# A change to a kernel

A Trainium2 kernel in raw Bass. Each change is traced through the code before it is run; then its result is given, and at the end why.

## The inputs

From the reference program:

~~~python
kernel_name = 'mk_sandwich_d2_jaxref_r8_e1bb50'
~~~

The reference program's inputs, by name, type and shape:

~~~text
L0_attn_data: float32 [2, 1024, 128]
L0_attn_W_qkv: float32 [128, 3072]
L0_attn_b_qkv: float32 [3072]
L0_attn_W_out: float32 [1024, 128]
L0_attn_b_out: float32 [128]
L0_ffn_enc_W: float32 [128, 256]
L0_ffn_enc_b: float32 [256]
L0_ffn_s2c_W: float32 [256, 64]
L0_ffn_s2c_b: float32 [64]
L0_ffn_rW1: float32 [64, 64]
L0_ffn_rb1: float32 [64]
L0_ffn_rW2: float32 [64, 8]
L0_ffn_rb2: float32 [8]
L0_ffn_We1: float32 [8, 64, 128]
L0_ffn_be1: float32 [8, 128]
L0_ffn_We2: float32 [8, 128, 64]
L0_ffn_be2: float32 [8, 64]
L0_ffn_c2s_W: float32 [64, 256]
L0_ffn_c2s_b: float32 [256]
L0_ffn_dec_W: float32 [256, 128]
L0_ffn_dec_b: float32 [128]
L0_ffn_ln_g: float32 [128]
L0_ffn_ln_b: float32 [128]
L1_attn_w_qkv: float32 [384, 128]
L1_attn_b_qkv: float32 [384]
L1_attn_w_o: float32 [128, 128]
L1_attn_b_o: float32 [128]
L1_ffn_Wr: float32 [128, 8]
L1_ffn_W1: float32 [8, 128, 512]
L1_ffn_b1: float32 [8, 512]
L1_ffn_W2: float32 [8, 512, 128]
L1_ffn_b2: float32 [8, 128]
~~~

## The kernel

This version passes the check below. Parts that the changes do not touch are left out, as marked.

~~~python
from contextlib import ExitStack
import concourse.bass as bass
from concourse import mybir
F32 = mybir.dt.float32
F32R = mybir.dt.float32r
BF16 = mybir.dt.bfloat16
ALU = mybir.AluOpType
ACT = mybir.ActivationFunctionType
X = mybir.AxisListType.X
P = 128
EPS = 1e-5
BANK = 512
TILES = BANK // P
# ... lines 14 to 24 left out
def wait(eng, sem, value):
    if not (isinstance(value, int) and value <= 0):
        eng.wait_ge(sem, value)
class Chain:
    def __init__(self, eng, sem, before=0):
        self.eng, self.sem, self.before, self.n = eng, sem, before, 0
    def link(self, ins):
        ins.then_inc(self.sem, 1)
        self.n += 1
        self.eng.wait_ge(self.sem, self.before + self.n)
def embed(nc, m, s):
    with ExitStack() as ctx:
        stats = ctx.enter_context(nc.sbuf_tensor("em_stats", [P, TILES, 6], F32))
        mv = ctx.enter_context(nc.sbuf_tensor("em_mv", [P, 4, TILES, 2], F32))
        rstd = ctx.enter_context(nc.sbuf_tensor("em_rstd", [P, 4, TILES], F32))
        xn = ctx.enter_context(nc.sbuf_tensor("em_xn", [P, 4, TILES, P], F32))
        turned = [ctx.enter_context(nc.psum_tensor(f"em_turned{c}", [P, BANK], F32)) for c in range(4)]
# ... lines 42 to 102 left out
def attention(nc, m, s):
    with ExitStack() as ctx:
        def sb(name, shape, dt=F32):
            return ctx.enter_context(nc.sbuf_tensor(name, shape, dt))
# ... lines 107 to 226 left out
        def _(pe):
# ... lines 228 to 232 left out
            def project_qk(u, what, c, p, n):
# ... lines 234 to 239 left out
                nc.tensor.matmul(out[:, :], w_lo[:, j, :], m.xT_hi[:, cols], start=False, stop=True
                                 ).then_inc(s["shared_full"][u.bank(what, c)], 1)
            def project_v(u, j, n):
                out = take(u, "v", j)
                for t in range(TILES):
                    tok = n * 1024 + (j * TILES + t) * P
                    last = nc.tensor.matmul(out[:, t * P:(t + 1) * P], m.xT[:, tok:tok + P], w_v[:, :],
                                            start=True, stop=True)
                last.then_inc(s["shared_full"][u.bank("v", j)], 1)
            def find_maxima(u, slot, place, p, n):
# ... lines 250 to 258 left out
                nc.tensor.matmul(out[:, :], q_both[n][h][:, qt * P:(qt + 1) * P], k_hi[n][h][:, C[kc]],
                                 start=True, stop=True).then_inc(s["shared_full"][u.bank("max", i)], 1)
            def shift_row(u, h, c, p, n):
# ... lines 262 to 268 left out
                last.then_inc(s["shared_full"][u.bank(f"row{h}", c)], 1)
            def score(p, n, kt, h, prepared, between):
# ... lines 271 to 273 left out
                wait(pe, s["exp_done"][h], (p * 2 + n) * 8 + kt)
                for part, (w, q, start) in enumerate(((k_hi, q_both, True), (k_lo, q_shift, False))):
# ... lines 276 to 278 left out
                    if part == 1:
                        last.then_inc(s["scores_ready"][h], 1)
                    between(h * 2 + part)
            def weigh(p, n, kt, between):
                for h in range(2):
                    pe.wait_ge(s["exp_done"][h], (p * 2 + n) * 8 + kt + 1)
                if kt == 0:
                    wait(pe, s["raw_out_ready"], p * 2 + n)
                for c in range(2):
                    for h in range(2):
                        last = nc.tensor.matmul(pv[HALF[h], C[c]], v[n][:, kt, HALF[h]],
                                                probs[h][:, kt % RING, C[c]], start=kt == 0, stop=kt == 7)
                    if c == 1:
                        last.then_inc(s["weighed"], 1)
                    between(4 + 2 * c)
                    between(5 + 2 * c)
            def sum_rows(u, p, n):
                for h in range(2):
                    pe.wait_ge(s["keys_added"][h], (p * 2 + n + 1) * 7)
                for c in range(2):
# ... lines 299 to 302 left out
                    last.then_inc(s["shared_full"][u.bank("sum", c)], 1)
            def project_out(u, p, n):
                pe.wait_ge(s["w_out_loaded"], p * 16 + 16)
                pe.wait_ge(s["normalised"], p * 2 + n + 1)
                for c in range(2):
                    out = take(u, "proj", c)
                    nc.tensor.matmul(out[:, :], w_out[:, :], heads_out[:, C[c]], start=True, stop=True
                                     ).then_inc(s["shared_full"][u.bank("proj", c)], 1)
# ... lines 311 to 363 left out
        def _(act):
            def got(u, *name):
                act.wait_ge(s["shared_full"][u.bank(*name)], u.earlier(*name) + 1)
# ... lines 367 to 375 left out
            def shift_rows(u, h, n):
                r = SHIFT_ROW[h]
                for c in range(2):
                    ps = got(u, f"row{h}", c)
                    nc.scalar.copy(q_shift[n][h][r:r + 1, C[c]], ps[r:r + 1, :]
                                   ).then_inc(s["shared_free"][u.bank(f"row{h}", c)], 1)
            def fetch_sums(u, p, n):
                wait(act, s["sum_cols_ready"], (p * 2 + n) * 32)
                for c in range(2):
                    ps = got(u, "sum", c)
                    nc.scalar.copy(row_sum[:, C[c]], ps[:, :]).then_inc(s["shared_free"][u.bank("sum", c)], 1)
            def exponentials(p, n, kt, first):
                st = p * 2 + n
                for h in range(2):
                    act.wait_ge(s["scores_ready"][h], st * 8 + kt + 1)
                    if kt >= RING or not first:
                        act.wait_ge(s["weighed"], st * 8 + kt - RING + 1)
                        act.wait_ge(s["keys_added"][h], st * 7 + (max(kt - RING, 1) if kt >= RING else kt + RING - 7))
                    nc.scalar.activation(probs[h][:, kt % RING, :], scores[h][:, :], ACT.Exp,
                                         scale=HD ** -0.5).then_inc(s["exp_done"][h], 1)
            def fetch_out(p, n):
                st = p * 2 + n
                act.wait_ge(s["weighed"], st * 8 + 8)
                wait(act, s["normalised"], st)
# ... lines 400 to 432 left out
        def _(dve):
            def got(u, *name):
                dve.wait_ge(s["shared_full"][u.bank(*name)], u.earlier(*name) + 1)
                return shared[u.bank(*name)]
            def done(u, *name):
                dve.wait_ge(s["shared_free"][u.bank(*name)], u.earlier(*name) + 1)
            def remainders(u, what, p, n):
                j = "qk".index(what)
                for c in range(2):
# ... lines 442 to 448 left out
                    last.then_inc(s["shared_free"][u.bank(what, c)], 1)
            def values(u, n):
                bias = b_v[:, :].unsqueeze(1).broadcast_to([P, TILES, P])
                for j in range(2):
                    ps = got(u, "v", j)
                    nc.vector.tensor_tensor(v[n][:, j * TILES:(j + 1) * TILES, :],
                                            ps[:, :].rearrange("p (t d) -> p t d", t=TILES), bias, ALU.add
                                            ).then_inc(s["shared_free"][u.bank("v", j)], 1)
            def find_maxima(u, slot):
                for i in MAXIMA[slot]:
                    h, qt, kc = i // 16, i % 16 // 2, i % 2
                    ps = got(u, "max", i)
                    nc.vector.tensor_reduce(maxima[:, h, qt, kc:kc + 1], ps[:, :], X, ALU.max
                                            ).then_inc(s["shared_free"][u.bank("max", i)], 1)
# ... lines 463 to 467 left out
            def invert(p, n):
                st = p * 2 + n
                dve.wait_ge(s["sum_cols_ready"], st * 32 + 32)
                wait(dve, s["inv_stored"], st * 16)
# ... lines 472 to 478 left out
            def add_projection(u, n):
                for c in range(2):
                    ps = got(u, "proj", c)
                    y = m.yT[:, n * 1024 + c * BANK:n * 1024 + (c + 1) * BANK]
                    nc.vector.tensor_tensor(y, ps[:, :], y, ALU.add).then_inc(s["shared_free"][u.bank("proj", c)], 1)
# ... lines 484 to 512 left out
            nc.vector.memset(m.yT[:, :], 0.0).then_inc(s["yT_clear"], 1)
# ... lines 514 to 531 left out
        def _(pool):
# ... lines 533 to 544 left out
            def step(p, n, first=False):
                st = p * 2 + n
                for kt in range(1, 8):
                    for h in range(2):
                        pool.wait_ge(s["exp_done"][h], st * 8 + kt + 1)
# ... lines 550 to 553 left out
                        else:
                            pool.wait_ge(s["keys_added"][h], st * 7 + kt - 1)
                            a = key_sum[n][h][:, :]
                        nc.gpsimd.tensor_tensor(key_sum[n][h][:, :], a, probs[h][:, kt % RING, :], ALU.add
                                                ).then_inc(s["keys_added"][h], 1)
# ... lines 559 to 563 left out
class Norms:
# ... lines 565 to 568 left out
    def norm(self, src, out):
        nc, dve = self.nc, self.chain.eng
        nc.vector.memset(self.carrier[:, :], 0.0)
        for t, tile in enumerate(src):
            last = nc.vector.bn_stats(self.stats[:, t, :], tile)
        self.chain.link(last)
        nc.vector.memset(self.carrier[:, :], 0.0)
        for t in range(len(src)):
            last = nc.vector.bn_aggr(self.mv[:, t, :], self.stats[:, t, :])
        last.then_inc(self.var_ready, 1)
        self.done = self.done + 1
        dve.wait_ge(self.root_ready, self.done)
        self.chain.link(nc.vector.reciprocal(self.rstd[:, :], self.rstd[:, :]))
        made = []
        for t, tile in enumerate(src):
            made.append(nc.vector.tensor_scalar(out[:, t, :], tile, self.mv[:, t, 0:1], self.rstd[:, t:t + 1],
                                                ALU.subtract, ALU.mult))
        return made[TILES - 1::TILES]
# ... lines 587 to 593 left out
def pick_two(nc, ch, t, logits, bias, rank, weights_wanted, weights_ready, value):
# ... lines 595 to 603 left out
    def choose(values, best, chosen):
        ch.link(nc.vector.tensor_reduce(best[:, :], values, X, ALU.max))
        ch.link(nc.vector.tensor_tensor(t.score[:, :, :], values, wide(best), ALU.is_equal))
        ch.link(nc.vector.tensor_tensor(t.score[:, :, :], t.score[:, :, :], ranks, ALU.mult))
        ch.link(nc.vector.tensor_reduce(t.first[:, :], t.score[:, :, :], X, ALU.max))
        ch.link(nc.vector.tensor_tensor(chosen[:, :, :], t.score[:, :, :], wide(t.first), ALU.is_equal))
    choose(t.logit[:, :, :], t.best1, t.chosen1)
    ch.link(nc.vector.scalar_tensor_tensor(out=t.rest[:, :, :], in0=t.chosen1[:, :, :], scalar=LEAST,
                                           in1=t.logit[:, :, :], op0=ALU.mult, op1=ALU.add))
# ... lines 613 to 615 left out
    ch.link(nc.vector.tensor_tensor(t.chosen1[:, :, :], t.chosen1[:, :, :], wide(t.weight1), ALU.mult))
    ch.link(nc.vector.tensor_tensor(t.chosen2[:, :, :], t.chosen2[:, :, :], wide(t.weight2), ALU.mult))
    return nc.vector.tensor_tensor(t.gates[:, :, :], t.chosen1[:, :, :], t.chosen2[:, :, :], ALU.add)
def weigh_two(nc, act, t, weights_wanted, weights_ready, value):
    act.wait_ge(weights_wanted, value)
    nc.scalar.activation(t.weight1[:, :], t.gap[:, :], ACT.Sigmoid)
    nc.scalar.activation(t.weight2[:, :], t.gap[:, :], ACT.Sigmoid, scale=-1.0).then_inc(weights_ready, 1)
def tiles_of(a):
    return [a[:, t, :] for t in range(a.shape[1])]
# ... lines 625 to 630 left out
        sb(f"{name}_{what}", [P, tiles]) for what in ("best1", "best2", "first", "gap", "weight1", "weight2"))
    return g
# ... lines 633 to 640 stand in the diff
    w.r1_raw, w.e1_raw = sb("r1_raw", [P, M0]), sb("e1_raw", [P, EXPERTS, P])
    w.r2, w.e2 = sb("r2", [M0, EXPERTS]), sb("e2", [P, EXPERTS, M0])
# ... lines 643 to 651 left out
def load_ffn0_weights(sp, m, s):
    w = m.ffn0
    def load(dst, src):
        sp.dma_start(dst, src).then_inc(s["f0_loaded"], 16)
# ... lines 656 to 678 left out
def ffn0(nc, m, s):
    with ExitStack() as ctx:
        def sb(name, shape, dt=F32):
            return ctx.enter_context(nc.sbuf_tensor(name, shape, dt))
# ... lines 683 to 687 left out
        post = sb("post", [P, 2 * TILES, P])
        xn = sb("xn", [P, 2 * TILES, P])
        xT_hi, xT_lo = m.xT_hi, m.xT_lo
# ... lines 691 to 697 stand in the diff
        g = [gating_buffers(sb, f"g0_{p}", 2 * TILES) for p in range(2)]
        mixed = [sb(f"mixed0_{p}", [P, PAIR]) for p in range(2)]
        gate_rows = [sb(f"gate_rows{p}", [P, EXPERTS // 2, PAIR]) for p in range(2)]
        gates_dram = nc.dram_tensor("gates", [2, EXPERTS, PAIR], F32, kind="Internal").ap()
        hidden = [[sb(f"hidden0_{c}{j}", [P, BANK]) for j in range(2)] for c in range(2)]
        part = [m.yT[:, c * BANK:(c + 1) * BANK] for c in range(2)]
        def pb(name):
            return ctx.enter_context(nc.psum_tensor(name, [P, BANK], F32))
        turned = [pb(f"turned0_{c}") for c in range(2)]
        narrow = [pb(f"narrow0_{c}") for c in range(2)]
        hid = [pb(f"hid0_{c}") for c in range(2)]
# ... lines 709 to 714 stand in the diff
        ROWS = [slice(0, TILES), slice(TILES, 2 * TILES)]
        HALF = [slice(0, M0), slice(M0, P)]
        block = ctx.enter_context(nc.Block())
        @block.sync
        def _(sp):
# ... lines 720 to 722 left out
            for p in range(2):
                sp.wait_ge(s["f0_gates_T"], p * 2 + 2)
                sp.dma_start(gates_dram[p], gates_T[:, :]).then_inc(s["f0_gates_stored"], 16)
                sp.wait_ge(s["f0_gates_stored"], p * 16 + 16)
                for e in range(EXPERTS):
                    sp.dma_start(gate_rows[p][HALF[e % 2], e // 2, :], gates_dram[p, e].partition_broadcast(M0)
                                 ).then_inc(s["f0_rows"][e // 2], 16)
        @block.gpsimd
        def _(pool):
            nc.gpsimd.memset(e1_lo[M0:P, :, :].bitcast(F32), 0.0)
            nc.gpsimd.memset(r1_lo[M0:P, :].bitcast(F32), 0.0).then_inc(s["f0_split"], 1)
            pool.wait_ge(s["f0_split"], 1)
            pool.wait_ge(s["f0_w_hi"], 1)
            for n, (lo, raw, hi) in enumerate(((enc_lo[:, :], w.enc_raw[:, :], enc_hi[:, :]),
                                               (r1_lo[0:M0, :], w.r1_raw[0:M0, :], r1_hi[0:M0, :]),
                                               (e1_lo[0:M0, :, :], w.e1_raw[0:M0, :, :], e1_hi[0:M0, :, :]))):
                nc.gpsimd.tensor_tensor(lo, raw, hi.bitcast(F32), ALU.subtract).then_inc(s["f0_split"], 1)
                if n < 2:
# ... lines 741 to 762 stand in the diff
                            pe.wait_ge(s["f0_xT_hi"], p * 2 + 2)
                        pe.wait_ge(s["f0_split"], 4)
                        for j in range(2):
                            cols, out = slice(j * P, (j + 1) * P), WIDE_FRONT[c][j][:, :]
                            nc.tensor.matmul(out, enc_hi[:, cols], xT_hi[:, COLS[c]], start=True, stop=False)
# ... lines 768 to 787 stand in the diff
                            j = c * TILES + t
# ... lines 789 to 813 stand in the diff
                            tok = c * BANK + t * P
                            for j in range(2):
# ... lines 816 to 826 stand in the diff
                                         ).then_inc(s["f0_q"], 1)
                    for c in range(2):
                        if c == 1:
                            pe.wait_ge(s["f0_qT"], p * 2 + 2)
                        for t in range(TILES):
                            tok = c * BANK + t * P
                            last = nc.tensor.matmul(WIDE_BACK[c][t // 2][:, (t % 2) * 256:(t % 2) * 256 + 256],
                                                    xT2[:, tok:tok + P],
# ... lines 835 to 838 left out
            def expert_hidden(p, k):
                c = k % 2
                for j in range(2):
                    e = k // 2 * 2 + j
                    wait(pe, s["f0_hidden"], (p * STEPS0 + k - 1) * 2 + j + 1)
                    nc.tensor.matmul(hid[j][:, :], e1_hi[:, e, :], cont[p][:, COLS[c]], start=True, stop=False)
                    nc.tensor.matmul(hid[j][:, :], e1_lo[:, e, :], cont[p][:, COLS[c]], start=False, stop=True
                                     ).then_inc(s["f0_hidden_sum"], 1)
            def expert_out(p, k):
                c = k % 2
                pe.wait_ge(s["f0_hidden"], (p * STEPS0 + k) * 2 + 2)
                wait(pe, s["f0_part"], p * STEPS0 + k - 1)
                for j in range(2):
# ... lines 852 to 927 stand in the diff
                        nc.scalar.activation(m.qT[:, tok:tok + BANK], narrow[c][:, :], ACT.Identity,
                                             bias=w.q_b[:, 0:1]).then_inc(s["f0_qT"], 1)
            def relu(p, k):
                c = k % 2
                for j in range(2):
                    e = k // 2 * 2 + j
                    act.wait_ge(s["f0_hidden_sum"], (p * STEPS0 + k) * 2 + j + 1)
# ... lines 935 to 958 stand in the diff
            norms = Norms(nc, ch, m.carrier, s["f0_var"], s["f0_root"], m.eps, stats, mv, rstd, 0)
            def x_of(p):
# ... lines 961 to 1011 stand in the diff
                            tile = p * 2 * TILES + 4 * c + 2 * j
                            nc.vector.tensor_tensor(m.kv[:, tile:tile + 2, :],
                                                    WIDE_BACK[c][j][:, :].rearrange("p (t d) -> p t d", t=2),
                                                    w.kv_b[:, :].unsqueeze(1).broadcast_to([P, 2, 2 * P]), ALU.add
                                                    ).then_inc(s["f0_kv_read"], 1)
            def weigh(p, k):
                c, pair = k % 2, k // 2
                dve.wait_ge(s["f0_eout"], p * STEPS0 + k + 1)
                dve.wait_ge(s["f0_rows"][pair], p * 32 + 32)
                to = part[c][:, :] if pair else mixed[p][:, COLS[c]]
                nc.vector.scalar_tensor_tensor(out=to, in0=eout[c][:, :], scalar=w.e2_b[:, pair:pair + 1],
                                               in1=gate_rows[p][:, pair, COLS[c]], op0=ALU.add, op1=ALU.mult
                                               ).then_inc(s["f0_part"], 1)
                if pair:
                    dve.wait_ge(s["f0_part"], p * STEPS0 + k + 1)
                    ins = nc.vector.tensor_tensor(mixed[p][:, COLS[c]], mixed[p][:, COLS[c]], part[c][:, :], ALU.add)
                    if pair < EXPERTS // 2 - 1:
# ... lines 1029 to 1049 stand in the diff
def linear_attention(nc, m, s):
    with ExitStack() as ctx:
# ... lines 1052 to 1056 left out
        turned = ctx.enter_context(nc.psum_tensor("wo_turned", [P, P], F32))
# ... lines 1058 to 1064 left out
        def _(pe):
# ... lines 1066 to 1071 left out
            nc.tensor.transpose(turned[:, :], w_ordered[:, :], m.ident[:, :]).then_inc(s["wo_turned"], 1)
# ... lines 1073 to 1102 left out
FRONT_LINKS = NORMS1 * 2 + GATE_LINKS + 3
EXPERT_LINKS = EXPERTS
TAIL_LINKS = 3
def ffn1(nc, m, s):
    with ExitStack() as ctx:
        def sb(name, shape, dt=F32):
            return ctx.enter_context(nc.sbuf_tensor(name, shape, dt))
# ... lines 1110 to 1115 left out
        post = sb("post1", [P, TILES, P])
        xn = sb("xn1", [P, TILES, P])
# ... lines 1118 to 1126 left out
        def pb(name, shape):
            return ctx.enter_context(nc.psum_tensor(name, shape, F32))
# ... lines 1129 to 1131 left out
        eout = [pb(f"eout1_{b}", [P, BANK]) for b in range(2)]
        turned_t = turned[:, :].rearrange("p (t d) -> p t d", t=TILES)
# ... lines 1134 to 1148 left out
        def _(pool):
            for dst, src in ((bo[:, :], m.inputs["b_o1"].partition_broadcast(P)), (wr[:, :], m.inputs["Wr"]), (b2[:, :], m.inputs["b2"])):
                pool.dma_start(dst, src).then_inc(s["f1_small_loaded"], 16)
# ... lines 1152 to 1157 left out
        def _(pe):
# ... lines 1159 to 1165 left out
            def turn_x(i):
# ... lines 1167 to 1170 left out
            def route(i):
# ... lines 1172 to 1175 left out
            def turn_gates(i):
# ... lines 1177 to 1186 left out
            def expert_hidden(i, k):
                e, c = k // HC, k % HC
                if k >= 4 or not (isinstance(i, int) and i == 0):
                    pe.wait_ge(s["f1_hidden"], i * STEPS + (k - 3))
                cols = slice(c * P, (c + 1) * P)
                nc.tensor.matmul(hid[c][:, :], w1_hi[:, e, cols], chunk_cols(m.xT_hi, i), start=True, stop=False)
                nc.tensor.matmul(hid[c][:, :], w1_hi[:, e, cols], chunk_cols(m.xT_lo, i), start=False, stop=False)
                nc.tensor.matmul(hid[c][:, :], w1_lo[:, e, cols], chunk_cols(m.xT_hi, i), start=False, stop=True
                                 ).then_inc(s["f1_hidden_sum"], 1)
            def expert_out(i, k):
                e, c = k // HC, k % HC
                pe.wait_ge(s["f1_hidden"], i * STEPS + (k + 1))
                if c == 0 and (e >= 2 or not (isinstance(i, int) and i == 0)):
                    pe.wait_ge(s["f1_part"], i * EXPERTS + (e - 1))
                for t in range(TILES):
                    last = nc.tensor.matmul(eout_t[e % 2][:, t, :], hidden[c][:, t * P:(t + 1) * P],
                                            m.w2[:, e, c, :], start=c == 0 and t == 0, stop=c == HC - 1,
                                            skip_group_check=True)
                last.then_inc(s["f1_eout"], 1)
            def experts(i, last=False):
                for k in range(STEPS):
                    e, c = k // HC, k % HC
                    if isinstance(i, int) and i == 0 and c == 0:
                        pe.wait_ge(s["w1_split"], e + 1)
                    if not last:
                        if (e, c) == (2, 0):
                            pe.wait_ge(s["f1_biased"], i + 1)
                            attended(i + 1)
                        if (e, c) == (5, 0):
                            turn_x(i + 1)
                        if (e, c) == (6, 0):
                            route(i + 1)
                    expert_hidden(i, k)
                    if k == 0:
                        turn_gates(i)
                    if k == 2:
                        bias(i)
                    if k >= 2:
                        expert_out(i, k - 2)
                for k in (STEPS - 2, STEPS - 1):
                    expert_out(i, k)
# ... lines 1228 to 1236 left out
        def _(act):
# ... lines 1238 to 1250 left out
            def experts(i, first=False, last=False):
                norms = norms_of(NORMS1 if first else i * (NORMS1 + 1) + (NORMS1 - 1))
                for k in range(STEPS):
                    e, c = k // HC, k % HC
                    act.wait_ge(s["f1_hidden_sum"], i * STEPS + (k + 1))
                    if k >= HC or not first:
                        act.wait_ge(s["f1_eout"], i * STEPS + (k - HC + 1))
                    nc.scalar.activation(hidden[c][:, :], hid[c][:, :], ACT.Gelu, bias=b1[:, e, c:c + 1]
                                         ).then_inc(s["f1_hidden"], 1)
                    if k == 0:
                        take_gates(i)
                    if k == 1 and not first:
                        norms.root(act)
                    if last:
                        continue
                    if (e, c) == (1, 3):
                        take_q(i + 1)
                    if (e, c) in ((2, 3), (3, 3)):
                        norms.root(act)
                    if (e, c) == (5, 0):
                        take_x(i + 1)
                    if (e, c) == (6, 3):
                        weigh_two(nc, act, g, s["f1_gap"], s["f1_weights"], i + 2)
# ... lines 1274 to 1277 left out
            norms = norms_of(0)
# ... lines 1279 to 1289 left out
        def _(dve):
            def norms_of(ch, before):
                return Norms(nc, ch, m.carrier, s["f1_var"], s["f1_root"], m.eps, stats, mv, rstd, before)
            def x_of(i):
                return m.x[:, bass.ts(i, TILES), :]
# ... lines 1295 to 1302 left out
            def normalise(i, norms):
                norms.norm(x_tiles(i), xn)[-1].then_inc(s["f1_xn"], 1)
# ... lines 1305 to 1313 left out
            def tail(i, before):
                ch = Chain(dve, s["f1_tail"], i * TAIL_LINKS)
                norms = norms_of(ch, before)
                ch.link(norms.norm(tiles_of(mixed), final)[-1])
                nc.vector.tensor_tensor(x_of(i), x_of(i), final[:, :, :], ALU.add).then_inc(s["f1_x_out"], 1)
                assert ch.n == TAIL_LINKS, (ch.n, TAIL_LINKS)
            def experts(i, first=False, last=False):
# ... lines 1321 to 1327 left out
                front = None if last else Chain(dve, s["f1_front"], (i + 1) * FRONT_LINKS)
                norms = norms_of(front, norms_before)
                for e in range(EXPERTS):
                    gate = gates[:, :, e:e + 1].broadcast_to([P, TILES, P])
                    dve.wait_ge(s["f1_eout"], i * STEPS + (e + 1) * HC)
                    nc.vector.tensor_tensor(part[:, :, :], eout_t[e % 2], gate, ALU.mult).then_inc(s["f1_part"], 1)
# ... lines 1334 to 1353 left out
            front = Chain(dve, s["f1_front"])
            norms = norms_of(front, 0)
            add_attention(0, front, norms)
            normalise(0, norms)
            split_x(0)
            find_gates(0, front)
            experts(0, first=True)
            with dve.Fori(1, CHUNKS - 1) as i:
                experts(i)
            experts(CHUNKS - 1, last=True)
# ... lines 1364 to 1375 left out
f0_dec f0_dec_sum f0_decoded f0_dve f0_enc f0_enc2 f0_eout f0_gap f0_gates f0_gates_T f0_gates_stored
f0_gates_turned f0_hidden f0_hidden_sum f0_kv f0_kv_read f0_loaded f0_logits f0_mixed f0_part f0_q f0_qT
f0_root f0_router f0_spikes f0_spikes2 f0_split f0_tanh f0_var f0_w_hi f0_weights f0_x2_turned f0_xT2 f0_xT_hi
f0_xT_lo f0_x_turned f0_xn f0_xn2 f0_y_turned f1_attended f1_bias f1_biased f1_dve f1_eout f1_front f1_gap
f1_gates f1_gates_T f1_gates_turned f1_hidden f1_hidden_sum f1_loaded f1_logits f1_part f1_qT f1_root
f1_small_loaded f1_tail f1_var f1_weights f1_xT_hi f1_xT_lo f1_x_out f1_x_turned f1_xn filled ident0
ident_ready inv_stored inv_sum_ready inverted leading_copied leading_ready mix_ready mixed1 neg_max_ready
normalised pair_loaded qkv_T_ready qkv_turned rank_ready raw_out_ready same_head stored sum_cols_ready
vk_masked vk_summed w1_hi_ready w1_loaded w1_split w_hi_ready w_out_loaded w_split weighed wo_loaded
wo_ordered wo_ready wo_turned yT_clear
""".split()
SEMAPHORE_LISTS = {'x_loaded': 4, 'shared_free': 2, 'shared_full': 2, 'exp_done': 2, 'scores_ready': 2, 'keys_added': 2, 'f0_rows': 4}
def build(nc, inputs, out):
    m = Buffers()
    m.inputs = inputs
    m.out_tiles = out.rearrange("n (t p) d -> p (n t) d", p=P)
    with ExitStack() as ctx:
        def sb(name, shape, dt=F32):
            return ctx.enter_context(nc.sbuf_tensor(name, shape, dt))
        ctx.enter_context(nc.allow_non_contiguous_dma(reason="biases as columns"))
        s = {name: ctx.enter_context(nc.semaphore(name)) for name in SEMAPHORES}
        for name, count in SEMAPHORE_LISTS.items():
# ... lines 1398 to 1402 left out
        m.yT = sb("yT", [P, 2048])
        m.qT = m.xT
        m.ident, m.ident_bf = sb("ident", [P, P]), sb("ident_bf", [P, P], BF16)
# ... lines 1406 to 1431 left out
~~~

## The check

Each version is built for the chip and then run in the instruction-level simulator with its race detector on. The run must end, and the outputs must be finite and agree with the reference within bounds. A version can fail by a data race, a semaphore race, a deadlock, NaN or inf, wrong values, a read of memory that it has not written, or a refusal by the build. The simulator fills memory that was never written with NaN and refuses most reads of bytes that still belong to an earlier tile.

## Change 1, to the kernel above

~~~diff
--- before.py
+++ after.py
@@ -633,8 +633,17 @@
 M0, H0 = 64, 256
 PAIR = 2 * BANK
 STEPS0 = EXPERTS
-FRONT = {"norm_y": 0, "norm_x": 2, "turn_x": 4, "encode": 4, "condense": 5, "route": 6, "gate": 6, "turn_gates": 7}
-BACK = {"spread": 0, "decode": 1, "norm": 2, "affine": 3, "norm_again": 4, "norm_x": 6, "turn_x": 7, "attend": 7}
+FFN0_ORDER = [
+    ("norm_y", 0), ("norm_x", 0), ("turn_x", 0), ("norm_y", 1), ("encode", 0), ("condense", 0), ("norm_x", 1),
+    ("route", 0), ("gate", 0), ("turn_gates", 0),
+    ("turn_x", 1), ("encode", 1), ("experts", 0, 0), ("condense", 1), ("experts", 0, 1), ("experts", 0, 2),
+    ("route", 1), ("experts", 0, 3), ("gate", 1), ("experts", 0, 4), ("turn_gates", 1), ("experts", 0, 5),
+    ("experts", 0, 6), ("experts", 0, 7),
+    ("experts", 1, 0), ("spread", 0), ("experts", 1, 1), ("decode", 0), ("experts", 1, 2), ("experts", 1, 3),
+    ("norm", 0), ("experts", 1, 4), ("affine", 0), ("experts", 1, 5), ("experts", 1, 6), ("norm_again", 0),
+    ("experts", 1, 7),
+    ("spread", 1), ("decode", 1), ("norm_x_again", 0), ("turn_x_again", 0), ("norm", 1), ("attend", 0), ("affine", 1),
+    ("norm_again", 1), ("norm_x_again", 1), ("turn_x_again", 1), ("attend", 1)]
 def ffn0_weights(nc, m, sb):
     w = m.ffn0 = Buffers()
     w.enc_raw, w.s2c = sb("enc_raw", [P, H0]), sb("s2c", [P, 2, M0])
@@ -691,7 +700,8 @@
         spikes = sb("spikes", [P, 2, PAIR])
         router = sb("router", [M0, PAIR])
         gates_T = sb("gates_T", [EXPERTS, PAIR])
-        decoded = sb("decoded", [P, 2 * TILES, P])
+        decoded = [sb("decoded", [P, 2 * TILES, P]),
+                   m.yT[:, PAIR:2 * PAIR].rearrange("p (t d) -> p t d", t=2 * TILES)]
         xT2 = spikes[:, 0, :]
         stats, mv, rstd = sb("stats0", [P, 2 * TILES, 6]), sb("mv0", [P, 2 * TILES, 2]), sb("rstd0", [P, 2 * TILES])
         cont = [sb(f"cont{p}", [P, PAIR], F32R) for p in range(2)]
@@ -709,6 +719,7 @@
         eout = [pb(f"eout0_{c}") for c in range(2)]
         turned_t = [a[:, :].rearrange("p (t d) -> p t d", t=TILES) for a in turned]
         logits = turned[0][:, 0:2 * TILES * EXPERTS].rearrange("p (t e) -> p t e", t=2 * TILES)
+        TURNED_Y = [turned_t, [a[:, :].rearrange("p (t d) -> p t d", t=TILES) for a in eout]]
         WIDE_FRONT = [narrow, turned]
         WIDE_BACK = [turned, narrow]
         COLS = [slice(0, BANK), slice(BANK, PAIR)]
@@ -741,22 +752,21 @@
                     pool.wait_ge(s["f0_split"], n + 2)
         @block.tensor
         def _(pe):
-            def turn(c, src):
+            def turn(out, src):
                 for t in range(TILES):
-                    last = nc.tensor.transpose(turned_t[c][:, t, :], src(t), m.ident[:, :])
+                    last = nc.tensor.transpose(out[:, t, :], src(t), m.ident[:, :])
                 return last
-            def front(p, place):
-                if place == FRONT["norm_y"]:
-                    if p:
-                        pe.wait_ge(s["f0_gates_T"], p * 2)
+            def front(piece, p):
+                if piece == "norm_y":
                     for c in range(2):
                         tok = p * PAIR + c * BANK
-                        turn(c, lambda t: m.yT[:, tok + t * P:tok + (t + 1) * P]).then_inc(s["f0_y_turned"], 1)
-                if place == FRONT["turn_x"]:
+                        turn(TURNED_Y[p][c], lambda t: m.yT[:, tok + t * P:tok + (t + 1) * P]).then_inc(s["f0_y_turned"], 1)
+                if piece == "turn_x":
+                    wait(pe, s["f0_gates_T"], p * 2)
                     for c in range(2):
                         pe.wait_ge(s["f0_xn"], p * 2 + c + 1)
-                        turn(c, lambda t: xn[:, c * TILES + t, :]).then_inc(s["f0_x_turned"], 1)
-                if place == FRONT["encode"]:
+                        turn(turned_t[c], lambda t: xn[:, c * TILES + t, :]).then_inc(s["f0_x_turned"], 1)
+                if piece == "encode":
                     for c in range(2):
                         pe.wait_ge(s["f0_xT_lo"], p * 2 + c + 1)
                         if c == 1:
@@ -768,20 +778,20 @@
                             nc.tensor.matmul(out, enc_hi[:, cols], xT_lo[:, COLS[c]], start=False, stop=False)
                             nc.tensor.matmul(out, enc_lo[:, cols], xT_hi[:, COLS[c]], start=False, stop=True
                                              ).then_inc(s["f0_enc"], 1)
-                if place == FRONT["condense"]:
+                if piece == "condense":
                     for c in range(2):
                         for j in range(2):
                             pe.wait_ge(s["f0_spikes"], p * 4 + 2 * c + 2)
                             last = nc.tensor.matmul(narrow[c][0:M0, :], w.s2c[:, j, :], spikes[:, j, COLS[c]],
                                                     start=j == 0, stop=j == 1)
                         last.then_inc(s["f0_cont"], 1)
-                if place == FRONT["route"]:
+                if piece == "route":
                     for c in range(2):
                         pe.wait_ge(s["f0_cont_lo"], p * 2 + c + 1)
                         nc.tensor.matmul(narrow[c][0:M0, :], r1_hi[:, :], cont[p][:, COLS[c]], start=True, stop=False)
                         nc.tensor.matmul(narrow[c][0:M0, :], r1_lo[:, :], cont[p][:, COLS[c]], start=False, stop=True
                                          ).then_inc(s["f0_router"], 1)
-                if place == FRONT["gate"]:
+                if piece == "gate":
                     for c in range(2):
                         pe.wait_ge(s["f0_tanh"], p * 2 + c + 1)
                         for t in range(TILES):
@@ -789,25 +799,23 @@
                             last = nc.tensor.matmul(logits[:, j, :], router[:, j * P:(j + 1) * P], w.r2[:, :],
                                                     start=True, stop=True)
                     last.then_inc(s["f0_logits"], 1)
-                if place == FRONT["turn_gates"]:
+                if piece == "turn_gates":
                     pe.wait_ge(s["f0_gates"], p + 1)
                     for c in range(2):
                         for t in range(TILES):
                             last = nc.tensor.transpose(turned[c][0:EXPERTS, t * P:(t + 1) * P],
                                                        g[p].gates[:, c * TILES + t, :], m.ident[:, :])
                         last.then_inc(s["f0_gates_turned"], 1)
-            def back(p, place):
-                if place == BACK["spread"]:
+            def back(piece, p):
+                if piece == "spread":
                     pe.wait_ge(s["f0_gates_T"], 4)
-                    if p:
-                        pe.wait_ge(s["f0_kv_read"], p * 4)
-                        pe.wait_ge(s["f0_qT"], p * 2)
+                    wait(pe, s["f0_dec_sum"], p * 2)
                     for c in range(2):
                         pe.wait_ge(s["f0_mixed"], p * 2 + c + 1)
                         for j in range(2):
                             nc.tensor.matmul(WIDE_BACK[c][j][:, :], w.c2s[:, j * P:(j + 1) * P], mixed[p][:, COLS[c]],
                                              start=True, stop=True).then_inc(s["f0_enc2"], 1)
-                if place == BACK["decode"]:
+                if piece == "decode":
                     for c in range(2):
                         pe.wait_ge(s["f0_spikes2"], p * 4 + 2 * c + 2)
                         for t in range(TILES):
@@ -816,11 +824,13 @@
                                 last = nc.tensor.matmul(turned_t[c][:, t, :], spikes[:, j, tok:tok + P],
                                                         w.dec[:, j, :], start=j == 0, stop=j == 1)
                         last.then_inc(s["f0_dec"], 1)
-                if place == BACK["turn_x"]:
+                if piece == "turn_x_again":
+                    pe.wait_ge(s["f0_dec_sum"], 4)
+                    wait(pe, s["f0_kv_read"], p * 4)
                     for c in range(2):
                         pe.wait_ge(s["f0_xn2"], p * 2 + c + 1)
-                        turn(c, lambda t: xn[:, c * TILES + t, :]).then_inc(s["f0_x2_turned"], 1)
-                if place == BACK["attend"]:
+                        turn(turned_t[c], lambda t: xn[:, c * TILES + t, :]).then_inc(s["f0_x2_turned"], 1)
+                if piece == "attend":
                     for c in range(2):
                         pe.wait_ge(s["f0_xT2"], p * 2 + c + 1)
                         nc.tensor.matmul(narrow[c][:, :], qkv_T[:, 0, :], xT2[:, COLS[c]], start=True, stop=True
@@ -852,76 +862,74 @@
                     last = nc.tensor.matmul(eout[c][HALF[j], :], w.e2[:, k // 2 * 2 + j, :], hidden[c][j][:, :],
                                             start=True, stop=True)
                 last.then_inc(s["f0_eout"], 1)
-            def experts(p, beside, other):
-                expert_hidden(p, 0)
-                for k in range(STEPS0):
-                    if k + 1 < STEPS0:
-                        expert_hidden(p, k + 1)
-                    expert_out(p, k)
-                    beside(other, k)
+            def experts(p, k):
+                if k == 0:
+                    expert_hidden(p, 0)
+                if k + 1 < STEPS0:
+                    expert_hidden(p, k + 1)
+                expert_out(p, k)
             pe.wait_ge(s["f0_loaded"], 16 * FFN0_LOADS)
             for c in range(3):
                 last = nc.tensor.transpose(hid[0][:, c * P:(c + 1) * P], w.qkv_raw[:, c, :], m.ident[:, :])
             last.then_inc(s["qkv_turned"], 1)
-            for k in range(STEPS0):
-                front(0, k)
             pe.wait_ge(s["qkv_T_ready"], 1)
-            experts(0, front, 1)
-            experts(1, back, 0)
-            for k in range(STEPS0):
-                back(1, k)
+            for piece, p, *k in FFN0_ORDER:
+                if piece == "experts":
+                    experts(p, *k)
+                front(piece, p)
+                back(piece, p)
         @block.scalar
         def _(act):
             norms = Norms(nc, None, m.carrier, s["f0_var"], s["f0_root"], m.eps, stats, mv, rstd, 0)
-            def front(p, place):
-                if place == FRONT["norm_y"] or place == FRONT["norm_x"]:
+            def front(piece, p):
+                if piece in ("norm_y", "norm_x"):
                     norms.root(act)
-                if place == FRONT["turn_x"]:
+                if piece == "turn_x":
                     for c in range(2):
                         act.wait_ge(s["f0_x_turned"], p * 2 + c + 1)
                         nc.scalar.copy(xT_hi[:, COLS[c]], turned[c][:, :]).then_inc(s["f0_xT_hi"], 1)
-                if place == FRONT["encode"]:
+                if piece == "encode":
                     for c in range(2):
                         for j in range(2):
                             act.wait_ge(s["f0_enc"], p * 4 + 2 * c + j + 1)
                             nc.scalar.activation(spikes[:, j, COLS[c]], WIDE_FRONT[c][j][:, :], ACT.Sigmoid,
                                                  bias=w.enc_b[:, j:j + 1]).then_inc(s["f0_spikes"], 1)
-                if place == FRONT["condense"]:
+                if piece == "condense":
                     for c in range(2):
                         act.wait_ge(s["f0_cont"], p * 2 + c + 1)
                         nc.scalar.activation(cont[p][0:M0, COLS[c]], narrow[c][0:M0, :], ACT.Identity,
                                              bias=w.s2c_b[:, 0:1]).then_inc(s["f0_cont_hi"], 1)
-                if place == FRONT["route"]:
+                if piece == "route":
                     for c in range(2):
                         act.wait_ge(s["f0_router"], p * 2 + c + 1)
                         nc.scalar.activation(router[:, COLS[c]], narrow[c][0:M0, :], ACT.Tanh, bias=w.r1_b[:, 0:1]
                                              ).then_inc(s["f0_tanh"], 1)
-                if place == FRONT["gate"]:
+                if piece == "gate":
                     weigh_two(nc, act, g[p], s["f0_gap"], s["f0_weights"], p + 1)
-                if place == FRONT["turn_gates"]:
+                if piece == "turn_gates":
                     wait(act, s["f0_gates_stored"], p * 16)
                     for c in range(2):
                         act.wait_ge(s["f0_gates_turned"], p * 2 + c + 1)
                         nc.scalar.copy(gates_T[:, COLS[c]], turned[c][0:EXPERTS, :]).then_inc(s["f0_gates_T"], 1)
-            def back(p, place):
-                if place == BACK["spread"]:
+            def back(piece, p):
+                if piece == "spread":
                     for c in range(2):
                         for j in range(2):
                             act.wait_ge(s["f0_enc2"], p * 4 + 2 * c + j + 1)
                             nc.scalar.activation(spikes[:, j, COLS[c]], WIDE_BACK[c][j][:, :], ACT.Sigmoid,
                                                  bias=w.c2s_b[:, j:j + 1]).then_inc(s["f0_spikes2"], 1)
-                if place == BACK["decode"]:
+                if piece == "decode":
                     for c in range(2):
                         act.wait_ge(s["f0_dec_sum"], p * 2 + c + 1)
-                        nc.scalar.activation(decoded[:, ROWS[c], :], decoded[:, ROWS[c], :], ACT.Sigmoid
+                        nc.scalar.activation(decoded[p][:, ROWS[c], :], decoded[p][:, ROWS[c], :], ACT.Sigmoid
                                              ).then_inc(s["f0_decoded"], 1)
-                if place in (BACK["norm"], BACK["norm_again"], BACK["norm_x"]):
+                if piece in ("norm", "norm_again", "norm_x_again"):
                     norms.root(act)
-                if place == BACK["turn_x"]:
+                if piece == "turn_x_again":
                     for c in range(2):
                         act.wait_ge(s["f0_x2_turned"], p * 2 + c + 1)
                         nc.scalar.copy(xT2[:, COLS[c]], turned[c][:, :]).then_inc(s["f0_xT2"], 1)
-                if place == BACK["attend"]:
+                if piece == "attend":
                     for c in range(2):
                         act.wait_ge(s["f0_q"], p * 2 + c + 1)
                         tok = p * PAIR + c * BANK
@@ -935,24 +943,22 @@
                     wait(act, s["f0_eout"], p * STEPS0 + k - 1)
                     nc.scalar.activation(hidden[c][j][:, :], hid[j][:, :], ACT.Relu, bias=w.e1_b[:, e:e + 1]
                                          ).then_inc(s["f0_hidden"], 1)
-            def experts(p, beside, other):
-                relu(p, 0)
-                for k in range(STEPS0):
-                    if k + 1 < STEPS0:
-                        relu(p, k + 1)
-                    beside(other, k)
+            def experts(p, k):
+                if k == 0:
+                    relu(p, 0)
+                if k + 1 < STEPS0:
+                    relu(p, k + 1)
             act.wait_ge(s["qkv_turned"], 1)
             nc.scalar.copy(qkv_T[:, :, :], hid[0][:, 0:3 * P].rearrange("p (c d) -> p c d", c=3)
                            ).then_inc(s["qkv_T_ready"], 1)
             nc.scalar.copy(enc_hi[:, :], w.enc_raw[:, :])
             nc.scalar.copy(r1_hi[:, :], w.r1_raw[:, :])
             nc.scalar.copy(e1_hi[:, :, :], w.e1_raw[:, :, :]).then_inc(s["f0_w_hi"], 1)
-            for k in range(STEPS0):
-                front(0, k)
-            experts(0, front, 1)
-            experts(1, back, 0)
-            for k in range(STEPS0):
-                back(1, k)
+            for piece, p, *k in FFN0_ORDER:
+                if piece == "experts":
+                    experts(p, *k)
+                front(piece, p)
+                back(piece, p)
         @block.vector
         def _(dve):
             ch = Chain(dve, s["f0_dve"])
@@ -961,51 +967,51 @@
                 return m.x[:, p * 2 * TILES:(p + 1) * 2 * TILES, :]
             def over_rows(row):
                 return row[:, :].unsqueeze(1).broadcast_to([P, 2 * TILES, P])
-            def front(p, place):
-                if place == FRONT["norm_y"]:
+            def front(piece, p):
+                if piece == "norm_y":
                     dve.wait_ge(s["f0_y_turned"], p * 2 + 2)
-                    ch.link(norms.norm([tile for c in range(2) for tile in tiles_of(turned_t[c])], post)[-1])
-                if place == FRONT["norm_x"]:
+                    ch.link(norms.norm([tile for c in range(2) for tile in tiles_of(TURNED_Y[p][c])], post)[-1])
+                if piece == "norm_x":
                     ch.link(nc.vector.tensor_tensor(x_of(p), x_of(p), post[:, :, :], ALU.add))
                     for last in norms.norm(tiles_of(x_of(p)), xn):
                         last.then_inc(s["f0_xn"], 1)
-                if place == FRONT["turn_x"]:
+                if piece == "turn_x":
                     for c in range(2):
                         dve.wait_ge(s["f0_xT_hi"], p * 2 + c + 1)
                         nc.vector.tensor_tensor(xT_lo[:, COLS[c]], turned[c][:, :], xT_hi[:, COLS[c]].bitcast(F32),
                                                 ALU.subtract).then_inc(s["f0_xT_lo"], 1)
-                if place == FRONT["condense"]:
+                if piece == "condense":
                     for c in range(2):
                         dve.wait_ge(s["f0_cont_hi"], p * 2 + c + 1)
                         nc.vector.scalar_tensor_tensor(out=cont[p][M0:P, COLS[c]], in0=narrow[c][0:M0, :],
                                                        scalar=w.s2c_b[:, 0:1],
                                                        in1=cont[p][0:M0, COLS[c]].bitcast(F32),
                                                        op0=ALU.add, op1=ALU.subtract).then_inc(s["f0_cont_lo"], 1)
-                if place == FRONT["gate"]:
+                if piece == "gate":
                     dve.wait_ge(s["f0_logits"], p + 1)
                     pick_two(nc, ch, g[p], logits, w.r2_b, m.rank, s["f0_gap"], s["f0_weights"], p + 1
                              ).then_inc(s["f0_gates"], 1)
                     dve.wait_ge(s["f0_gates"], p + 1)
-            def back(p, place):
-                if place == BACK["decode"]:
+            def back(piece, p):
+                if piece == "decode":
                     for c in range(2):
                         dve.wait_ge(s["f0_dec"], p * 2 + c + 1)
-                        nc.vector.tensor_tensor(decoded[:, ROWS[c], :], turned_t[c],
+                        nc.vector.tensor_tensor(decoded[p][:, ROWS[c], :], turned_t[c],
                                                 w.dec_b[:, :].unsqueeze(1).broadcast_to([P, TILES, P]), ALU.add
                                                 ).then_inc(s["f0_dec_sum"], 1)
-                if place == BACK["norm"]:
+                if piece == "norm":
                     dve.wait_ge(s["f0_decoded"], p * 2 + 2)
-                    ch.link(norms.norm(tiles_of(decoded), post)[-1])
-                if place == BACK["affine"]:
+                    ch.link(norms.norm(tiles_of(decoded[p]), post)[-1])
+                if piece == "affine":
                     ch.link(nc.vector.tensor_tensor(post[:, :, :], post[:, :, :], over_rows(w.ln_g), ALU.mult))
                     ch.link(nc.vector.tensor_tensor(post[:, :, :], post[:, :, :], over_rows(w.ln_b), ALU.add))
-                if place == BACK["norm_again"]:
-                    ch.link(norms.norm(tiles_of(post), decoded)[-1])
-                if place == BACK["norm_x"]:
-                    ch.link(nc.vector.tensor_tensor(x_of(p), x_of(p), decoded[:, :, :], ALU.add))
+                if piece == "norm_again":
+                    ch.link(norms.norm(tiles_of(post), decoded[p])[-1])
+                if piece == "norm_x_again":
+                    ch.link(nc.vector.tensor_tensor(x_of(p), x_of(p), decoded[p][:, :, :], ALU.add))
                     for last in norms.norm(tiles_of(x_of(p)), xn):
                         last.then_inc(s["f0_xn2"], 1)
-                if place == BACK["attend"]:
+                if piece == "attend":
                     for c in range(2):
                         for j in range(2):
                             dve.wait_ge(s["f0_kv"], p * 4 + 2 * c + j + 1)
@@ -1029,21 +1035,16 @@
                         ch.link(ins)
                     else:
                         ins.then_inc(s["f0_mixed"], 1)
-            def experts(p, beside, other):
-                for k in range(STEPS0):
-                    weigh(p, k)
-                    beside(other, k)
             for e in range(EXPERTS):
                 last = nc.vector.memset(m.rank[:, e:e + 1], float(EXPERTS - e))
             last.then_inc(s["rank_ready"], 1)
             dve.wait_ge(s["rank_ready"], 1)
             dve.wait_ge(s["f0_loaded"], 16 * FFN0_LOADS)
-            for k in range(STEPS0):
-                front(0, k)
-            experts(0, front, 1)
-            experts(1, back, 0)
-            for k in range(STEPS0):
-                back(1, k)
+            for piece, p, *k in FFN0_ORDER:
+                if piece == "experts":
+                    weigh(p, *k)
+                front(piece, p)
+                back(piece, p)
 D1 = P
 DH1 = 16
 HEADS1 = 8
~~~

### Trace

1. The diff in order.
   - FRONT/BACK become FFN0_ORDER, one list that all three compute engines walk.
   - `decoded` becomes a pair. The second is `m.yT[:, 1024:2048]`.
   - TURNED_Y sends the p=1 transposes of yT to the two `eout` banks.
   - PE: `turn` takes its output. The `f0_gates_T` wait moves from norm_y to turn_x. Spread waits `f0_dec_sum` instead of `f0_kv_read`/`f0_qT`. The second turn of x waits `f0_dec_sum` 4 and `f0_kv_read` p*4. `experts` takes one k.
   - ACT and DVE: the same regrouping, with `decoded[p]`.
   - SP and Pool programs are unchanged: `f0_gates_T`, `f0_gates_stored`, `f0_rows`, `gate_rows`.

2. Space and operands. PSUM still holds turned 2, narrow 2, hid 2, eout 2 = 8 banks. SBUF gains no allocation. Transposes write PSUM, DVE reads it, and `decoded[1]` is fp32 SBUF.

3. Is an `eout` bank overwritten while DVE still reads yT turned for p=1? PE norm_y 1 writes both banks, and DVE norm_y 1 waits `f0_y_turned` 4 and reads them. The first `expert_out(0,0)` comes after PE turn_x 1, which waits `f0_xn` 3 and 4. Those come from norm_x 1, after the link that ends norm_y 1. The banks are free.

4. `post` and `xn` in the new order. norm_x 0 links its add reading `post` before norm_y 1 rewrites it. norm_x 1 rewrites `xn`, read by PE turn_x 0. DVE turn_x 0 has already waited `f0_xT_hi` 2, which follows ACT's copies after `f0_x_turned` 2. Both are ordered.

5. Turned, narrow and spikes in the front.
   - turn_x 1 waits `f0_gates_T` 2, so ACT has copied the turned gates out.
   - encode 1 writes narrow after PE waited `f0_tanh` 2 in gate 0. Its c=1 half writes turned after `f0_xT_lo` 4.
   - ACT writes spikes in encode 1 after waiting `f0_cont` 2.
   - xT_hi is rewritten after ACT waited `f0_enc` 4. xT_lo is rewritten after DVE waited `f0_cont_hi` 2, which follows those matmuls.
   - Logits of p=1 go to turned[0] after condense 1 waited `f0_spikes` 8.
   These hold.

6. Progress of experts. First trip: PE does hidden(0,0), hidden(0,1) after `f0_hidden` 1 and 2, then out(0,0). ACT does relu(0,0) and relu(0,1). Middle, k=4: ACT relu(0,5) waits `f0_eout` 4, given by out(0,3). PE out(0,4) waits `f0_part` 3, given by weigh(0,2). Change of p: hidden(1,0) waits `f0_hidden` 15 and 16, from relu(0,7), and out(1,0) waits `f0_part` 7. Last, out(1,7) waits `f0_part` 14, from weigh(1,5). No cycle appears. The roots on ACT and norms on DVE follow one list, so they pair.

7. Back half.
   - spread 1 waits `f0_dec_sum` 2, so DVE has read turned. Narrow was released by `f0_spikes2` 4 in decode 0. Spikes are rewritten by ACT after its own `f0_dec_sum` 2.
   - DVE writes `decoded[1]` in decode 1, long after `f0_y_turned` 4 ended PE's reads. `part` covers yT columns 0..1023, disjoint from it.
   - `decoded[0]` survives until norm_x_again 0.
   - turn_x_again 0 waits `f0_dec_sum` 4 before touching turned. turn_x_again 1 waits `f0_kv_read` 4, covering turned, narrow and xT2. xn is rewritten for p=1 after DVE attend 0 waited for the kv matmuls, which follow turn_x_again 0.
   All these close.

8. SP depends on the order only through `sp.wait_ge(s["f0_gates_T"], p * 2 + 2)`. For each p it stores the gates, waits `f0_gates_stored`, then issues eight broadcasts with `.then_inc(s["f0_rows"][e // 2], 16)`. Both p share each of the four semaphores: p=0 brings 32, p=1 another 32. DVE weigh(0,k) waits `f0_rows[k//2]` at 32. Can p=1 rows be issued before DVE has passed the p=0 wait on the same semaphore?

9. Before the change: DVE gate 1 sat at place 6, after weigh(0,6). That weigh had waited `f0_rows[3]` ≥ 32, and earlier ones pairs 0 to 2. Turning gates 1 needed `f0_gates` 2, so `f0_gates_T` 4 and all p=1 rows came after every p=0 pair's first wait was met. All 32 counts of p=0 were in by then.

10. After the change the list reads `("experts", 0, 3), ("gate", 1), ("experts", 0, 4), ("turn_gates", 1)`. DVE runs weigh(0,3), having waited pairs 0 and 1 only, then gate 1, giving `f0_gates` 2, then weigh(0,4), whose wait is `f0_rows[2]` ≥ 32. PE reaches turn_gates 1 after out(0,4), needing `f0_part` 3, i.e. weigh(0,2), and `f0_gates` 2. ACT copies after `f0_gates_stored` 16 and `f0_gates_turned` 3 and 4; its relu(0,5) needs only `f0_eout` 4. Then `f0_gates_T` is 4, and SP stores, waits `f0_gates_stored` 32 and issues the p=1 rows. Nothing on this path needs weigh(0,4)'s wait, nor weigh(0,6)'s on `f0_rows[3]`.

11. Does another line order p=0's broadcasts before p=1's? SP never waits on `f0_rows`; the left-out lines 720-722 precede the loop. `f0_gates_stored` 32 counts only the two stores. Sharing SP's queue does not help: the Trainium skill's DMA page says completion is not FIFO per issuing engine, and that two DMAs in flight on one semaphore can fill each other's count. So `f0_rows[2]` can hold 16 from e=4 of p=0, a part of e=5's and a part of p=1's, and reach 32 with gate_rows[0] pair 2 incomplete. Pair 3 is the same: its first wait, in weigh(0,6), is further behind.

12. Would timing hide it? Probably the p=0 rows land long before, since much work lies between, so values would likely be right. The missing order remains, and a race detector looks at ordering: the wait for 32 is unordered against p=1's increments of the same semaphore. The accompanying data hazard on gate_rows[0] is reached only through that ambiguous wait.

13. Weighing. Bank reuse, aliasing of yT and progress all close. The sole open place is `f0_rows[2]` and `f0_rows[3]`, where moving gate 1 and turn_gates 1 earlier took away the order that kept p=1's increments behind p=0's waits. The forecast is a semaphore race reported there; the remaining doubt is whether the detector treats one queue's DMAs as ordered.

Verdict before the run: it fails with a semaphore race (chance of passing: 17 in 100).

### Result

The version failed with a semaphore race.

~~~text
SemaphoreRace: SP (I-3960) increments semaphore 228:f0_rows2 from 32 to 48 and is not ordered after DVE (I-4831)'s wait for it >= 32, which can be met by SP (I-3949) (incremented it to 16), SP (I-3950) (incremented it to 32) and also by SP (I-3950) (incremented it to 32) and this update: on hardware the wait may pass after either.
~~~

## Trying a fix

Steps 10 and 11 found this: DVE (I-4831) needs 32 on `f0_rows2` from SP (I-3949) and (I-3950), but p=1's (I-3960) is unordered. SP must await p=0's 32 on all four row semaphores before p=1 broadcasts, which mends `f0_rows[3]` too and keeps FFN0_ORDER.

~~~diff
--- before.py
+++ after.py
@@ -736,4 +736,6 @@
                 sp.dma_start(gates_dram[p], gates_T[:, :]).then_inc(s["f0_gates_stored"], 16)
                 sp.wait_ge(s["f0_gates_stored"], p * 16 + 16)
+                for pair in range(EXPERTS // 2):
+                    wait(sp, s["f0_rows"][pair], p * 32)
                 for e in range(EXPERTS):
                     sp.dma_start(gate_rows[p][HALF[e % 2], e // 2, :], gates_dram[p, e].partition_broadcast(M0)
~~~

For p=0 the helper emits no wait. For p=1 each wait for 32 counts both p=0 broadcasts of its pair, so every later increment follows the counted ones even if DVE has not waited yet. Those DMAs need nothing from the compute engines, so no cycle arises, and the totals stay 32 and 64. The remaining risk is a second fault of the new order, which the first message hid; steps 3 to 7 make that small. Chance of passing: 88 in 100.

The patched version passed the check.

The run confirms that SP's waits remove the race; the patched version was not run on a chip. The patch cures the fault and keeps FFN0_ORDER. It gives up the overlap of `p` 1's broadcasts with those of `p` 0. The waits for pairs 0 and 1 are not needed, since weigh(0,3) precedes gate 1. Moving `("gate", 1)` and `("turn_gates", 1)` behind `("experts", 0, 6)` would be another place (not run).

## Why change 1 failed

The rule for a `>=` wait that counts DMA increments: an increment that the wait did not count must be ordered after that wait or after the increments that it counted. The race report applies it, and the Trainium skill's DMA page gives its ground on a chip. Before the change, DVE's place for `gate` 1 behind `weigh(0, 6)` supplied the first of these orders for each pair's first wait; the repeated wait in `weigh(0, 7)` had the second. On a chip, timing probably hides the fault (not run).

The trace in hindsight. The forecast was right, and by the real cause. Steps 8 to 11 decided it, and the counts they give are right. One word of step 10 is false: relu(0,5) does not need only `f0_eout` 4, since it also waits `f0_hidden_sum` 11 and 12, from PE's hidden(0,5). That matmul needs no wait on `f0_rows[2]` or `f0_rows[3]` either, so the path stands. Step 12's timing remark is a guess that no run tests. Step 13's doubt about whether the detector orders one queue's DMAs is settled: it does not do so here. The message names only `f0_rows2`; the same fault on `f0_rows[3]` was not shown by itself. The patched version's pass supports the bank and `yT` checks of steps 2 to 7 in the simulator.

To carry over. When work is moved earlier on several engines, list the cumulative DMA semaphores that an unchanged queue raises in each round, and check that the next round's increments are still ordered after every wait of the previous round, or after the increments that those waits count.
